# A change to a kernel

A Trainium2 kernel in raw Bass. Each change is traced through the code before it is run; then its result is given, and at the end why.

## The inputs

The reference program's inputs, by name, type and shape:

~~~text
x: float32 [6250, 256]
src: int32 [206250]
dst: int32 [206250]
L0_gnn_W: float32 [256, 256]
L0_gnn_attn_l: float32 [4, 64]
L0_gnn_attn_r: float32 [4, 64]
L0_gnn_bias: float32 [256]
L0_mix_Wq: float32 [256, 256]
L0_mix_bq: float32 [256]
L0_mix_Wk: float32 [256, 256]
L0_mix_bk: float32 [256]
L0_mix_Wv: float32 [256, 256]
L0_mix_bv: float32 [256]
L0_mix_Wo: float32 [256, 256]
L0_mix_bo: float32 [256]
L0_mix_W1: float32 [256, 1024]
L0_mix_b1: float32 [1024]
L0_mix_W2: float32 [1024, 256]
L0_mix_b2: float32 [256]
L0_mix_ln1_g: float32 [256]
L0_mix_ln1_b: float32 [256]
L0_mix_ln2_g: float32 [256]
L0_mix_ln2_b: float32 [256]
L0_ffn_router_w1: float32 [256, 128]
L0_ffn_router_b1: float32 [128]
L0_ffn_router_w2: float32 [128, 6]
L0_ffn_router_b2: float32 [6]
L0_ffn_expert_w1: float32 [6, 256, 256]
L0_ffn_expert_b1: float32 [6, 256]
L0_ffn_expert_w2: float32 [6, 256, 256]
L0_ffn_expert_b2: float32 [6, 256]
L0_ffn_expert_w3: float32 [6, 256, 256]
L0_ffn_expert_b3: float32 [6, 256]
~~~

## The kernel

This version passes the check below. Parts that the changes do not touch are left out, as marked.

~~~python
from contextlib import ExitStack
import concourse.bass as bass
from concourse import mybir
N, D, E, H, HD = 6250, 256, 206250, 4, 64
P = 125
NT = N // P
TE = 128
PAIR = 2
NP = -(-E // (TE * PAIR))
EPAD = NP * PAIR * TE
BATCH = 4
BODY = 4
SLOTS = BATCH * BODY
SB = BATCH // PAIR
ROUNDS = -(-(NP + NT) * PAIR // SLOTS)
CH = -(-(ROUNDS * SLOTS // PAIR + 4) // 128)
ROW = D + H
NCB = NT + 1
MH, MD = 8, 32
FF = 1024
RH = 128
NE = 6
MT = 2
NJ = NT // MT
# ... lines 25 to 30 stand in the diff
KLOADS = 4
WLOADS = 31
WSPREAD = 20
WEXT_LINKS = 8
PACK = 64
NPACK = (CH * 128 - 2) // 4
BATCHES = ROUNDS * BODY
DEPTH = 4
PASS = 6
TRIPLES = -(-(NT + DEPTH - 1) // 2)
assert N == NT * P and NP == 2 * HALF and NT == AU * AR and AR % 2 == 0 and 2 * PASS == 3 * BODY and NT % 2 == 0
assert KV_ROUNDS + 3 * TRIPLES == ROUNDS - 1
class Chain:
    def __init__(self, engine, semaphore):
        self.engine, self.semaphore, self.base, self.n = engine, semaphore, 0, 0
    def start(self, base):
        self.base, self.n = base, 0
    def __call__(self, instruction):
        self.issue(instruction)
        self.wait()
    def issue(self, instruction):
        self.n += 1
        instruction.then_inc(self.semaphore, 1)
    def wait(self):
        self.engine.wait_ge(self.semaphore, self.base + self.n)
def unpack(packed, digit):
    value = packed // PACK ** digit if digit else packed
    return (value % PACK if digit < 3 else value).with_bounds(min_val=0, max_val=NT)
def mixer_batch(triple, half, s):
    n = half * PASS + s
    return KV_ROUNDS + triple * 3 + n // BODY, n % BODY
def active(i):
    return [b for b in range(DEPTH) if not isinstance(i, int) or 0 <= i - b < NT]
def parts(*sizes, end):
    at, slices = 0, []
    for size in sizes:
        size = -(-size // 8) * 8
        slices.append(slice(at, at + size))
        at += size
    return slices + [slice(at, end)]
def past(engine, semaphore, value):
    if not isinstance(value, int) or value > 0:
        engine.wait_ge(semaphore, value)
def gps_layer(nc, x, src, dst, gW, attn_l, attn_r, gbias, Wq, bq, Wk, bk, Wv, bv, Wo, bo, W1, b1, W2, b2,
# ... lines 75 to 82 left out
    xn_d = nc.dram_tensor("xn_d", (N, D), fp32, kind="Internal").ap()
    xT_d = nc.dram_tensor("xT_d", (NT * 128, 2 * P), fp32, kind="Internal").ap()
    base_d = nc.dram_tensor("base_d", (N, D), fp32, kind="Internal").ap()
    blk_d = nc.dram_tensor("blk_d", (1, CH * 128), i32, kind="Internal").ap()
# ... lines 87 to 89 left out
    with ctx:
# ... lines 91 to 95 left out
        ones = sb("ones", [128, 128])
# ... lines 97 to 108 left out
        xin = sb("xin", [P, 2, AU, D], fp32, stage)
        xT = sb("xT", [128, 2, AU, 2 * P], fp32, stage)
        fe = sb("fe", [P, 2, AU, ROW], fp32, stage)
        sg = sb("sg", [128, CH, PAIR * TE], i32, stage)
        dg = sb("dg", [128, CH, PAIR * TE], i32, stage)
        stage.close()
        acc = sb("acc", [P, NCB * ROW])
        x_part, xT_part, fe_part, step_part, rest_part = parts(
            2 * AU * D, 2 * AU * 2 * P, 2 * AU * ROW, 2 * CH * PAIR * TE, end=NCB * ROW)
# ... lines 118 to 132 left out
        srct = sb("srct", [128, CH * 128, PAIR], i32, edge)
        dstt = sb("dstt", [128, CH * 128, PAIR], fp32, edge)
        blk = sb("blk", [1, CH * 128 + SB], i32, edge)
# ... lines 136 to 139 left out
        first = sb("first", [1, NP], i32, tables)
        pos = sb("pos", [1, 2, NP], fp32, tables)
        step = sb("step", [128, CH], fp32, tables)
        below = sb("below", [128, HALF], fp32, tables)
# ... lines 144 to 151 left out
        S = sb("S", [128, BODY, BATCH, P], fp32, edge)
        ST = sb("ST", [128, 2, BATCH * TE], bf16, edge)
        arg = sb("arg", [128, 3, BATCH, H], fp32, edge)
        xn = sb("xn", [P, 2, AU, D], fp32, early)
        stat = sb("stat", [P, AU, 6], fp32, early)
        mv = sb("mv", [P, AU, 2], fp32, early)
        rstd = sb("rstd", [P, 2, AU], fp32, early)
        count = sb("count", [128, 2, CH], fp32, early)
        tpair = sb("tpair", [128, 4, CH], fp32, early)
        tpi = sb("tpi", [128, 2, CH], i32, early)
# ... lines 162 to 197 left out
        bank = [ctx.enter_context(nc.psum_tensor(f"bank{i}", [128, 512], fp32)) for i in range(8)]
        s_turn = sem("s_turn")
        s_const = sem("s_const")
# ... lines 201 to 204 left out
        s_first = sem("s_first")
        s_tab = sem("s_tab")
        s_pos = sem("s_pos")
        s_tpe = sem("s_tpe")
        s_pack = sem("s_pack")
        s_tix = sem("s_tix")
        s_tg = [sem(f"s_tg{i}") for i in range(CH)]
# ... lines 212 to 214 left out
        s_blk = sem("s_blk")
# ... lines 216 to 218 left out
        s_xn = sem("s_xn")
        s_xns = [sem(f"s_xns{i}") for i in range(2)]
# ... lines 221 to 296 left out
        m_f = sem("m_f")
        m_fT = sem("m_fT")
        m_fe = sem("m_fe")
        m_r = sem("m_r")
        m_rr = sem("m_rr")
        m_l = sem("m_l")
        m_lm = sem("m_lm")
        m_le = sem("m_le")
        m_d = sem("m_d")
        m_de = sem("m_de")
        m_wt = sem("m_wt")
        m_wT = sem("m_wT")
        m_we = sem("m_we")
        m_bb = sem("m_bb")
        m_c = sem("m_c")
        m_cl = sem("m_cl")
        m_s = sem("m_s")
        m_h1 = sem("m_h1")
        m_h1r = sem("m_h1r")
        m_h1l = sem("m_h1l")
        m_h2 = sem("m_h2")
        m_h2r = sem("m_h2r")
        m_h2l = sem("m_h2l")
        m_o = sem("m_o")
        m_oa = sem("m_oa")
        m_st = sem("m_st")
        m_ch = sem("m_ch")
        block = ctx.enter_context(nc.Block())
        def settle(engine):
            engine.sem_inc(s_turn, 1)
        @block.sync
        def _(sp):
            with nc.allow_non_contiguous_dma("first destination of each pair, biases by partition"):
                sp.dma_start(first[:, :], dst2[:, 0:1].rearrange("t e -> e t")).then_inc(s_first, 16)
            gl = [(wext[:, :, 0:D], gW.rearrange("(c p) n -> p c n", p=128)),
                  (lr[:, 0, :], attn_l.rearrange("h d -> (h d)").partition_broadcast(128)),
                  (lr[:, 1, :], attn_r.rearrange("h d -> (h d)").partition_broadcast(128))]
            for to, of in gl:
                sp.dma_start(to, of).then_inc(s_gload, 16)
            def blocks_of(dram, r, p):
                return dram[ds(r * (AU * p), AU * p), :].rearrange("(u p) n -> p u n", p=p)
            def load_x(i, v):
                past(sp, s_xn, (i * 2 + v - 1) * AU)
# ... lines 340 to 355 stand in the diff
            for v in range(2):
                store_normed(AR // 2 - 1, v)
            vectors = [(rows[:, n, :], v.partition_broadcast(128)) for n, v in
                       enumerate([bk, bv, bo, b2, g1, be1, g2, be2, gbias])]
            kl = [(wkv[:, :, 0:D], Wk.rearrange("(c p) n -> p c n", p=128)),
                  (wkv[:, :, D:2 * D], Wv.rearrange("(c p) n -> p c n", p=128))] + vectors[0:2]
            wl = vectors[2:]
            wl += [(wq[:, :, :], Wq.rearrange("(c p) n -> p c n", p=128)),
                   (wo[:, :, :], Wo.rearrange("(c p) n -> p c n", p=128)),
                   (r1[:, :, :], rw1.rearrange("(c p) n -> p c n", p=128)),
                   (r2[:, :], rw2), (e3b[:, :], eb3),
                   (rb2r[:, :], rb2.partition_broadcast(128))]
            for c in range(2):
                wl += [(w1[:, c, :], W1[c * 128:(c + 1) * 128, :]),
                       (w2[:, c * 4:(c + 1) * 4, :],
                        W2[c * (FF // 2):(c + 1) * (FF // 2), :].rearrange("(c p) n -> p c n", p=128))]
            for e in range(0, NE, 2):
                wl += [(to[:, e:e + 2, :, :], of[e:e + 2].rearrange("e (c p) n -> p e c n", p=128))
                       for to, of in ((x1, ew1), (x2, ew2), (x3, ew3))]
            nl = [(bqc[:, :], bq.rearrange("(c p) -> p c", p=128)),
                  (b1c[:, :], b1.rearrange("(c p) -> p c", p=128)),
                  (rb1c[:, :], rb1.rearrange("(c p) -> p c", p=128)),
                  (eb1c[:, :, :], eb1.rearrange("e (c p) -> p e c", p=128)),
                  (eb2c[:, :, :], eb2.rearrange("e (c p) -> p e c", p=128))]
            assert len(wl) + len(nl) == WLOADS and len(kl) == KLOADS
            for to, of in kl:
                sp.dma_start(to, of).then_inc(s_kload, 16)
            for v in range(2):
                sp.wait_ge(s_xts[v], 16 * (AR // 2))
                sp.wait_ge(s_xns[v], 16 * (AR // 2))
            sp.wait_ge(s_nt, 1)
            def load_kv(i):
                for u in range(2):
                    past(sp, s_kmm[u], i)
                    sp.dma_start(xm[:, u, :], xT_d[ds((i * 2 + u) * 128, 128), :]).then_inc(s_kx[u], 16)
            for i in range(WSPREAD):
                load_kv(i)
                sp.wait_ge(s_kmm[1], i + 1)
                with nc.allow_non_contiguous_dma("biases by partition"):
                    for to, of in (wl + nl)[i::WSPREAD]:
                        sp.dma_start(to, of).then_inc(s_wload, 16)
            with sp.Fori(WSPREAD, KV_ROUNDS) as i:
                load_kv(i)
            sp.wait_ge(s_kmm[0], KV_ROUNDS)
            def load_xm(m):
                past(sp, s_pq, m)
                sp.dma_start(xm[:, 0, :], xT_d[ds(m * 128, 128), :]).then_inc(s_xm, 16)
            def load_xr(m):
                past(sp, s_res, m)
                sp.dma_start(xr[:, :], xn_d[ds(m * P, P), :]).then_inc(s_xr, 16)
            def store_base(m):
                sp.wait_ge(s_o, m + 1)
                sp.dma_start(base_d[ds(m * P, P), :], ob[:, :]).then_inc(s_os, 16)
# ... lines 409 to 415 left out
            with sp.Fori(0, NT - 4) as i:
# ... lines 417 to 419 left out
            load_xr(NT - 1)
            for m in range(NT - 4, NT):
                store_base(m)
            sp.wait_ge(s_os, 16 * NT)
            def load_base(j):
                sp.wait_ge(m_x, j)
                for to, of in ((mx, x), (mq, xn_d), (mb, base_d)):
                    sp.dma_start(to[:, :, :], of[ds(j * MT * P, MT * P), :].rearrange("(s p) n -> p s n", p=P)
                                 ).then_inc(m_b, 16)
            def store_out(j):
                sp.wait_ge(m_oa, MT * NE * (j + 1))
                rows_of_tile = acc[:, ds(j * (MT * ROW), MT * ROW)].rearrange("p (s n) -> p s n", n=ROW)
                sp.dma_start(out[ds(j * MT * P, MT * P), :].rearrange("(s p) n -> p s n", p=P),
                             rows_of_tile[:, :, 0:D]).then_inc(m_st, 16)
            sp.wait_ge(s_acc, SB * (BATCHES + 1))
            load_base(0)
            load_base(1)
            with sp.Fori(0, NJ - 2) as j:
# ... lines 438 to 441 left out
            sp.wait_ge(m_st, 16 * NJ)
        @block.gpsimd
        def _(pool):
            pool.memset(ident[:, :], 0.0).then_inc(s_const, 1)
            pool.wait_ge(s_const, 1)
            pool.affine_select(out=ident[:, :], in_=ident[:, :], compare_op=ALU.not_equal, fill=1.0, base=0,
                               pattern=[[-1, 128]], channel_multiplier=1).then_inc(s_const, 1)
            pool.iota(iota[:, :], [[1, P]], base=0, channel_multiplier=0,
                      allow_small_or_imprecise_dtypes=True).then_inc(s_const, 1)
            pool.iota(pos[:, 1, :], [[1, NP]], base=0, channel_multiplier=0,
                      allow_small_or_imprecise_dtypes=True).then_inc(s_const, 1)
            pool.iota(step[:, :], [[128, CH]], base=0, channel_multiplier=1,
                      allow_small_or_imprecise_dtypes=True).then_inc(s_const, 1)
            pool.memset(acc[:, rest_part], 0.0).then_inc(s_az, 1)
            pool.wait_ge(s_tix, 1)
            def edge_rows(c):
                at_pair = bass.IndirectOffsetOnAxis(ap=tpi[:, 0, c:c + 1], axis=0)
                pool.indirect_dma_start(sg[:, c, :], None, src2, at_pair).then_inc(s_tg[c], 16)
                pool.indirect_dma_start(dg[:, c, :], None, dst2, at_pair).then_inc(s_tg[c], 16)
            for c in range(CH // 2):
                edge_rows(c)
            for c in range(CH // 2, CH):
                pool.wait_ge(s_xn, (c - CH // 2 + 1) * 2 * AU)
                edge_rows(c)
            pool.wait_ge(s_xn, NT)
            pool.memset(acc[:, x_part], 0.0).then_inc(s_az, 1)
            pool.wait_ge(s_f, NT)
            for v in range(2):
                pool.wait_ge(s_xts[v], 16 * (AR // 2))
            pool.memset(acc[:, xT_part], 0.0).then_inc(s_az, 1)
            for v in range(2):
                pool.wait_ge(s_fes[v], 16 * (AR // 2))
# ... lines 474 to 482 left out
            with pool.Fori(0, ROUNDS - 1) as k:
# ... lines 484 to 487 left out
            def base_rows(j):
# ... lines 489 to 491 left out
                for s in range(MT):
                    pc.issue(pool.tensor_tensor(mb[:, s, :], mb[:, s, :], rows[0:P, G2, :], ALU.mult))
                for s in range(MT):
                    pc.issue(pool.tensor_tensor(mx[:, s, :], mx[:, s, :], mq[:, s, :], ALU.add))
                pc.wait()
                for s in range(MT):
                    pc.issue(pool.tensor_tensor(mb[:, s, :], mb[:, s, :], rows[0:P, E2, :], ALU.add))
                pc.wait()
                for s in range(MT):
                    pc.issue(pool.tensor_tensor(mx[:, s, :], mx[:, s, :], mb[:, s, :], ALU.add))
            def graph_rows(j):
                past(pool, m_x, j)
                settle(pool)
                for s in range(MT):
                    sums = acc[:, ds((j * MT + s) * ROW, ROW)]
                    pc.issue(pool.tensor_tensor(mf[:, s, :].rearrange("p (h d) -> p h d", h=H),
                                          sums[:, 0:D].rearrange("p (h d) -> p h d", h=H),
                                          sums[:, D:ROW].unsqueeze(2).to_broadcast([P, H, HD]), ALU.mult))
                pc.wait()
                for s in range(MT):
                    pc(pool.tensor_tensor(mf[:, s, :], mf[:, s, :], rows[0:P, GB, :], ALU.add))
# ... lines 513 to 515 left out
            def rows_before_experts(j):
                settle(pool)
                for s in range(MT):
                    pc.issue(pool.tensor_scalar(mf[:, s, :], mf[:, s, :], 0.0, -1.0, ALU.max, ALU.add))
                pc.wait()
                for s in range(MT):
                    pc.issue(pool.tensor_tensor(mf[:, s, :], mf[:, s, :], mx[:, s, :], ALU.add))
# ... lines 523 to 525 left out
                for s in range(MT):
                    last = pool.tensor_tensor(acc[:, ds((j * MT + s) * ROW, D)], mf[:, s, :], me[:, s, :], ALU.add)
# ... lines 528 to 533 left out
            with pool.Fori(1, NJ) as j:
# ... lines 535 to 538 left out
        def _(act):
# ... lines 540 to 542 left out
            def block_T(i, v, u):
                act.wait_ge(s_xt[v], i * AU + u + 1)
# ... lines 545 to 547 left out
            def features(i, v, u):
                t = (i * 2 + v) * AU + u
# ... lines 550 to 555 left out
            def first_round(i, v, last=False):
                r = i * 2 + v
                block_T(i, v, 0)
                for u in range(AU):
                    if u + 1 < AU:
                        block_T(i, v, u + 1)
                    else:
                        act.wait_ge(s_xte, (r + 1) * AU)
                        act.dma_start(xT_d[ds(r * (AU * 128), AU * 128), :].rearrange("(u p) n -> p u n", p=128),
                                      xT[:, v, :, :]).then_inc(s_xts[v], 16)
                    if u == AU // 2 and not last:
                        deviations(r + 1)
                    features(i, v, u)
                act.wait_ge(s_fe, (r + 1) * AU)
                act.dma_start(feat_d[ds(r * (AU * P), AU * P), :].rearrange("(u p) n -> p u n", p=P),
                              fe[:, v, :, :]).then_inc(s_fes[v], 16)
            act.wait_ge(s_vconst, 1)
            deviations(0)
            with act.Fori(0, AR // 2 - 1) as i:
                for v in range(2):
                    first_round(i, v)
            first_round(AR // 2 - 1, 0)
            first_round(AR // 2 - 1, 1, last=True)
# ... lines 579 to 592 left out
            act.wait_ge(s_tf, CH)
            zero_sums(step_part)
            act.wait_ge(s_tc, CH)
            for bt in range(BODY):
                indices(bt, 0)
            for v in range(2):
                act.wait_ge(s_fes[v], 16 * (AR // 2))
# ... lines 600 to 616 left out
            with act.Fori(0, KV_ROUNDS) as i:
# ... lines 618 to 691 left out
            with act.Fori(2, NT // 2) as triple:
                two_passes(triple)
            for triple in range(NT // 2, TRIPLES):
# ... lines 695 to 752 left out
                            elu_exp(j + 1, s)
                    if e == 2:
                        if ahead:
                            row_deviations(j + 1)
                        weights_T(j)
                    if ahead:
                        if e == 3:
                            router_hidden(j + 1)
                        if e == 5:
                            router_exps(j + 1)
            def weights_high(e):
                for layer, w in enumerate((x1, x2, x3)):
                    act.activation(xh[layer][:, e, :, :], w[:, e, :, :], ACT.Copy).then_inc(m_xh, 1)
            act.wait_ge(s_acc, SB * (BATCHES + 1))
            for e in range(4):
                weights_high(e)
            for s in range(MT):
                elu_exp(0, s)
            for e in range(4, NE):
                weights_high(e)
            row_deviations(0)
            rows_T(0)
            place(0)
            router_hidden(0)
            router_exps(0)
            relus(0, 0, 0)
            tile_of_experts(0, True)
            with act.Fori(1, NJ - 1) as j:
                tile_of_experts(j, True)
            tile_of_experts(NJ - 1, False)
        @block.vector
        def _(dve):
            dve.memset(ones[:, :], 1.0)
            dve.memset(zero[:, :], 0.0)
            dve.memset(eps[:, :], EPS)
            dve.memset(nodes[:, :, :], 0.0)
            dve.memset(blk[:, 0:SB], 0)
            dve.memset(kvbd[:, :, :], 0.0).then_inc(s_vconst, 1)
            tab = Chain(dve, s_tab)
            dve.wait_ge(s_gload, 48)
            for c in range(2):
                for a in range(2):
                    tab(dve.tensor_tensor(prod[:, a, :], wext[:, c, 0:D], lr[:, a, :], ALU.mult))
# ... lines 796 to 820 stand in the diff
                ch.start(r * (AU + 1))
                dve.wait_ge(s_xin[v], (i + 1) * 16)
                for u in range(AU):
                    ch.issue(dve.bn_stats(stat[:, u, :], xin[:, v, u, :]))
                ch.wait()
                settle(dve)
                for u in range(AU):
                    last = dve.bn_aggr(mv[:, u, :], stat[:, u, :])
                last.then_inc(s_mv, 1)
                dve.wait_ge(s_sd, r + 1)
                ch(dve.reciprocal(rstd[:, 1, :], rstd[:, 0, :]))
                dve.wait_ge(s_xns[v], i * 16)
                dve.wait_ge(s_xt[v], i * AU)
                for u in range(AU):
                    dve.tensor_scalar(xn[:, v, u, :], xin[:, v, u, :], mv[:, u, 0:1], rstd[:, 1, u:u + 1],
                                      ALU.subtract, ALU.mult).then_inc(s_xn, 1)
            def edges_as_floats(c):
                dve.wait_ge(s_tg[c], 32)
                if c >= 2:
                    dve.wait_ge(s_tt, c - 1)
                dve.tensor_copy(sf[:, c % 2, :], sg[:, c, :])
                dve.tensor_scalar(df[:, c % 2, :], dg[:, c, :], tpair[:, 2, c:c + 1], None, ALU.subtract
                                  ).then_inc(s_tf, 1)
            def edge_columns(c):
                dve.wait_ge(s_tt, c + 1)
                dve.tensor_copy(srct[:, c * 128:(c + 1) * 128, :].rearrange("p s u -> p u s"),
                                bank[2 + c % 2][:, 0:PAIR * 128].rearrange("p (u s) -> p u s", u=PAIR))
# ... lines 848 to 857 stand in the diff
                for which in range(2):
                    more = digits[which][:, :, 3] if digit == 2 else packf[:, which, :]
                    pch(dve.scalar_tensor_tensor(out=packf[:, which, :], in0=more, scalar=float(PACK),
                                                 in1=digits[which][:, :, digit], op0=ALU.mult, op1=ALU.add))
            pch(dve.tensor_copy(pack[:, :, :], packf[:, :, :]))
            for c in range(CHUNK_ROUNDS):
                r = AR - CHUNK_ROUNDS + c
                first_round(r // 2, r % 2)
                if c:
                    edge_columns(c - 1)
                edges_as_floats(c)
            for c in range(CHUNK_ROUNDS, CH):
                edges_as_floats(c)
                edge_columns(c - 1)
            edge_columns(CH - 1)
            nch = Chain(dve, s_nch)
            dve.wait_ge(s_fe, NT)
            nch(dve.tensor_reduce(gmax[0:P, 0:H], nodes[:, 0:NT, 0:H].rearrange("p t h -> p h t"), AX, ALU.max))
            dve.memset(gmax[0:P, 4:5], 0.0).then_inc(s_gm, 1)
            dve.wait_ge(s_gm, 2)
            nch(dve.tensor_reduce(gmax[0:H, 5:6], bank[2][0:H, 0:P], AX, ALU.max))
            dve.tensor_scalar(gmax[0:H, 8:8 + H], ident[0:H, 0:H], gmax[0:H, 5:6], None, ALU.mult).then_inc(s_gm, 1)
            dve.wait_ge(s_gm, 4)
            nch(dve.tensor_copy(gmax[0:P, 12:16], bank[2][0:P, 256:256 + H]))
            one = ntmp[:, 0, :].rearrange("p (t h) -> p t h", h=2 * H)
            two = ntmp[:, 1, :].rearrange("p (t h) -> p t h", h=2 * H)
            nch(dve.tensor_tensor(one[:, :, 0:H], nodes[:, :, H:2 * H],
                                  gmax[0:P, 12:16].unsqueeze(1).to_broadcast([P, NCB, H]), ALU.add))
            nch(dve.tensor_copy(nodes[:, :, 0:H], nodes[:, :, H:2 * H]))
            nch(dve.scalar_tensor_tensor(out=nodes[:, :, H:2 * H], in0=one[:, :, 0:H], scalar=0.2,
                                         in1=one[:, :, 0:H], op0=ALU.mult, op1=ALU.max))
            flat = nodes[:, :, :].rearrange("p t h -> p (t h)")
            nch(dve.tensor_copy(nodep[:, 0, :], flat))
            nch(dve.tensor_tensor(ntmp[:, 0, :], flat, nodep[:, 0, :], ALU.subtract))
            nch(dve.tensor_copy(nodep[:, 1, :], ntmp[:, 0, :]))
            nch(dve.tensor_tensor(ntmp[:, 1, :], ntmp[:, 0, :], nodep[:, 1, :], ALU.subtract))
            dve.tensor_copy(nodep[:, 2, :], ntmp[:, 1, :]).then_inc(s_nt, 1)
            dve.wait_ge(s_nt, 1)
            def one_hots(n, ring):
                columns = dstt[:, ds(n * SB, SB), :].rearrange("p s u -> p (s u)")
                dve.tensor_tensor(S[:, ring, :, :], iota[:, :].unsqueeze(1).to_broadcast([128, BATCH, P]),
                                  columns.unsqueeze(2).to_broadcast([128, BATCH, P]), ALU.is_equal
                                  ).then_inc(s_S, 1)
            def packed(pair):
                return dve.value_load(pack[0:1, 0, ds(pair, 1)], min_val=0, max_val=PACK ** 4 - 1)
            def add_sum(n, q, at_sum):
# ... lines 904 to 907 left out
                dve.tensor_tensor(acc[:, ds(at_sum, ROW)], bank[2 + q][0:P, 0:ROW],
                                  acc[:, ds(at_sum, ROW)], ALU.add).then_inc(s_acc, 1)
            zch = Chain(dve, s_zch)
            def exponents(n, bt, rounds, sums=((), ())):
# ... lines 912 to 918 left out
                zch.issue(dve.tensor_tensor(arg[:, 0, :, :], slots[:, :, D:ROW], er[:, :, 0:H], ALU.add))
# ... lines 920 to 922 left out
                zch(dve.scalar_tensor_tensor(out=arg[:, 1, :, :], in0=arg[:, 0, :, :], scalar=0.2,
                                             in1=arg[:, 0, :, :], op0=ALU.mult, op1=ALU.max))
                dve.tensor_tensor(arg[:, 2, :, :], arg[:, 1, :, :], er[:, :, H:2 * H], ALU.subtract
                                  ).then_inc(s_arg, 1)
            def messages(n, bt):
# ... lines 928 to 930 left out
                dve.tensor_tensor(features, features,
                                  slots[:, :, D:ROW].unsqueeze(3).to_broadcast([128, BATCH, H, HD]), ALU.mult
# ... lines 933 to 952 left out
            dve.wait_ge(s_blk, 32)
            dve.wait_ge(s_tc, CH)
            for n in range(BODY - 1):
                one_hots(n, n)
            for v in range(2):
                dve.wait_ge(s_xns[v], 16 * (AR // 2))
# ... lines 959 to 964 left out
            def keys_in(i, u):
# ... lines 966 to 969 left out
                dve.tensor_tensor(vb[:, u, :, 0:128], bank[4][0:P, D:2 * D].rearrange("p (c n) -> p c n", c=2),
                                  rows[0:P, BV, :].rearrange("p (c n) -> p c n", c=2), ALU.add)
                kch(dve.tensor_tensor(kb[:, u, :], bank[4][0:P, 0:D], rows[0:P, BK, :], ALU.add))
                dve.tensor_scalar(ke[:, u, :], kb[:, u, :], 0.0, None, ALU.min).then_inc(s_km, 1)
            def keys_phi(i, u):
                dve.wait_ge(s_ke, i * 2 + u + 1)
                dve.scalar_tensor_tensor(out=kb[:, u, :], in0=kb[:, u, :], scalar=0.0, in1=ke[:, u, :],
                                         op0=ALU.max, op1=ALU.add).then_inc(s_kp, 1)
            with dve.Fori(0, KV_ROUNDS) as i:
# ... lines 979 to 999 left out
            def queries_phi(m):
                dve.wait_ge(s_qe, m + 1)
                dve.scalar_tensor_tensor(out=qb[:, :, :], in0=qb[:, :, :], scalar=0.0, in1=qe[:, :, :],
                                         op0=ALU.max, op1=ALU.add).then_inc(s_qp, 1)
            def attention(m):
# ... lines 1005 to 1009 left out
                mch(dve.tensor_scalar(z.rearrange("p (c h) -> p c h", c=2), both[:, :, 128:128 + H], 1e-6, None,
                                      ALU.add))
                mch(dve.reciprocal(z, z))
                dve.tensor_tensor(at[:, :].rearrange("p (c h d) -> p c h d", c=2, h=H),
                                  both[:, :, 0:128].rearrange("p c (h d) -> p c h d", h=H),
                                  z.rearrange("p (c h) -> p c h", c=2).unsqueeze(3).to_broadcast([P, 2, H, MD]),
                                  ALU.mult).then_inc(s_at, 1)
# ... lines 1017 to 1028 left out
            def first_residual(m):
                dve.wait_ge(s_po, m + 1)
                dve.wait_ge(s_xr, (m + 1) * 16)
                dve.tensor_tensor(res[:, 0, :], bank[5][0:P, 0:D], xr[:, :], ALU.add).then_inc(s_res, 1)
                moments(0, m, 16, s_mv1)
            def first_norm(m):
# ... lines 1035 to 1037 left out
                nln(dve.scalar_tensor_tensor(out=res[:, 0, :], in0=res[:, 0, :], scalar=zs[:, 16:17],
                                             in1=rows[0:P, G1, :], op0=ALU.subtract, op1=ALU.mult))
                dve.scalar_tensor_tensor(out=y[:, 0, :], in0=res[:, 0, :], scalar=zs[:, 22:23],
                                         in1=rows[0:P, E1, :], op0=ALU.mult, op1=ALU.add).then_inc(s_y, 1)
            def result(m):
                past(dve, s_os, m * 16)
                dve.tensor_scalar(ob[:, :], res[:, 1, :], zs[:, 18:19], zs[:, 23:24],
                                  ALU.subtract, ALU.mult).then_inc(s_o, 1)
            def second_residual(m):
# ... lines 1047 to 1049 left out
                dve.tensor_tensor(res[:, 1, :], bank[6][0:P, 0:D], y[:, 1, :], ALU.add).then_inc(s_r2, 1)
# ... lines 1051 to 1080 left out
            with dve.Fori(2, NT // 2) as triple:
                two_passes(triple)
            for triple in range(NT // 2, TRIPLES):
# ... lines 1084 to 1102 left out
            def norm_rows(j):
# ... lines 1104 to 1106 left out
                for s in range(MT):
                    last = dve.tensor_scalar(mn[:, s, :], acc[:, ds(at_rows(j, s), D)], mw[:, s, 0, 0:1],
                                             mw[:, s, 1, 1:2],
                                             ALU.subtract, ALU.mult)
                last.then_inc(m_f, 1)
            def logits_low(j):
                dve.wait_ge(m_l, j + 1)
                logits = bank[2][0:P, 0:MT * 8].rearrange("p (s n) -> p s n", s=MT)[:, :, 0:NE]
                mc(dve.tensor_tensor(mw[:, :, 2, 0:NE], logits,
                                     rb2r[0:P, :].unsqueeze(1).to_broadcast([P, MT, NE]), ALU.add))
                mc(dve.tensor_reduce(mw[:, :, 1, 2:3].rearrange("p s n -> p (s n)"), mw[:, :, 2, 0:NE], AX, ALU.max))
                dve.tensor_tensor(mw[:, :, 2, 0:NE], mw[:, :, 2, 0:NE],
                                  mw[:, :, 1, 2:3].to_broadcast([P, MT, NE]), ALU.subtract).then_inc(m_lm, 1)
            def probabilities(j):
                dve.wait_ge(m_le, j + 1)
                mc(dve.tensor_reduce(mw[:, :, 1, 3:4].rearrange("p s n -> p (s n)"), mw[:, :, 3, 0:NE], AX, ALU.add))
                mc(dve.reciprocal(mw[:, :, 1, 4:5], mw[:, :, 1, 3:4]))
                mc(dve.tensor_tensor(mw[:, :, 3, 0:NE], mw[:, :, 3, 0:NE],
                                     mw[:, :, 1, 4:5].to_broadcast([P, MT, NE]), ALU.mult))
            def top_two(j):
# ... lines 1127 to 1133 left out
                dve.tensor_tensor(mw[:, :, 7, 0:1], mw[:, :, 4, 1:2], mw[:, :, 4, 0:1], ALU.subtract
# ... lines 1135 to 1137 left out
            def routing_weights(j):
                dve.wait_ge(m_de, j + 1)
                mc.issue(dve.tensor_scalar(mw[:, :, 8, 1:2], mw[:, :, 8, 0:1], 1.0, None, ALU.add))
# ... lines 1141 to 1147 left out
                mc(dve.tensor_tensor(mw[:, :, 8, 3:4], mw[:, :, 8, 0:1], mw[:, :, 8, 2:3], ALU.mult))
                for r in range(2):
                    mc.issue(dve.tensor_tensor(mw[:, :, 11 + r, 0:NE], mw[:, :, 11 + r, 0:NE],
                                               mw[:, :, 8, 2 + r:3 + r].to_broadcast([P, MT, NE]), ALU.mult))
                mc.wait()
                past(dve, m_wT, j)
                dve.tensor_tensor(wt[:, :, :], mw[:, :, 11, 0:NE], mw[:, :, 12, 0:NE], ALU.add).then_inc(m_wt, 1)
                dve.wait_ge(m_wt, j + 1)
            def add_biases(j):
# ... lines 1157 to 1159 left out
                dve.tensor_tensor(tile, tile, bank[7][0:P, 0:MT * D].rearrange("p (s n) -> p s n", n=D), ALU.add
                                  ).then_inc(m_s, 1)
                dve.wait_ge(m_s, j + 1)
            def add_expert(j, e):
                dve.wait_ge(m_o, j * NE + e + 1)
                for s in range(MT):
# ... lines 1166 to 1168 left out
                    dve.scalar_tensor_tensor(out=rows_so_far, in0=bank[5 + e % 2][0:P, s * D:(s + 1) * D],
                                             scalar=wt[:, s, e:e + 1], in1=rows_so_far,
                                             op0=ALU.mult, op1=ALU.add).then_inc(m_oa, 1)
            def rows_low(j):
                dve.wait_ge(m_c, j + 1)
                dve.tensor_tensor(ms[:, 1, :, :], mfT[:, :, :], ms[:, 0, :, :], ALU.subtract).then_inc(m_cl, 1)
            def hidden_low(j, e, layer):
                dve.wait_ge((m_h1r, m_h2r)[layer], j * NE + e + 1)
                dve.tensor_tensor(hs[:, layer, e % 2, 1, :, :], hid[:, layer, :, :], hs[:, layer, e % 2, 0, :, :],
                                  ALU.subtract).then_inc((m_h1l, m_h2l)[layer], 1)
            def weights_low(e):
                for layer, w in enumerate((x1, x2, x3)):
                    dve.wait_ge(m_xh, e * 3 + layer + 1)
                    dve.tensor_tensor(xl[layer][:, e, :, :], w[:, e, :, :], xh[layer][:, e, :, :], ALU.subtract
                                      ).then_inc(m_xl, 1)
            def tile_of_experts(j, ahead, first=False):
                for e in range(NE):
# ... lines 1186 to 1200 left out
                    if e == 0 and not first:
# ... lines 1202 to 1204 left out
                    if ahead:
                        if e == 2:
                            norm_rows(j + 1)
                        if e == 5:
                            logits_low(j + 1)
                    if e >= 1:
                        add_expert(j, e - 1)
            dve.wait_ge(s_acc, SB * (BATCHES + 1))
            sums_of_weights = acc[:, :].rearrange("p (t n) -> p t n", n=ROW)[:, 0:NT, D:ROW]
            mc(dve.tensor_scalar(sums_of_weights, sums_of_weights, 1e-37, None, ALU.max))
            dve.reciprocal(sums_of_weights, sums_of_weights).then_inc(m_rc, 1)
            mc(dve.memset(mw[:, :, 3, :], -1.0))
            weights_low(0)
            dve.wait_ge(m_b, 48)
            for s in range(MT):
                mc.issue(dve.tensor_tensor(mb[:, s, :], mb[:, s, :], rows[0:P, G2, :], ALU.mult))
            for s in range(MT):
                mc.issue(dve.tensor_tensor(mx[:, s, :], mx[:, s, :], mq[:, s, :], ALU.add))
            mc.wait()
            for s in range(MT):
                mc.issue(dve.tensor_tensor(mb[:, s, :], mb[:, s, :], rows[0:P, E2, :], ALU.add))
            mc.wait()
            for s in range(MT):
                dve.tensor_tensor(mx[:, s, :], mx[:, s, :], mb[:, s, :], ALU.add).then_inc(m_bs, 1)
            for e in range(1, 4):
                weights_low(e)
            row_moments(0)
            norm_rows(0)
            weights_low(4)
            rows_low(0)
            logits_low(0)
            weights_low(5)
            hidden_low(0, 0, 0)
            before = mc.n
            tile_of_experts(0, True, first=True)
            links = mc.n - before
            with dve.Fori(1, NJ - 1) as j:
                mc.start(before + j * links)
                tile_of_experts(j, True)
            mc.start(before + (NJ - 1) * links)
            tile_of_experts(NJ - 1, False)
            add_expert(NJ - 1, NE - 1)
        @block.tensor
# ... lines 1248 to 1258 stand in the diff
                pe.wait_ge(s_xn, t + 1)
                past(pe, s_xte, t - 1 if u >= 2 else r * AU)
                for c in range(2):
                    last = pe.transpose(bank[4 + u % 2][:, c * P:(c + 1) * P], xn[:, v, u, c * 128:(c + 1) * 128],
                                        ident[0:P, 0:P])
                last.then_inc(s_xt[v], 1)
            def first_round(i, v):
                r = i * 2 + v
                block_T(r, v, 0)
                for u in range(AU):
                    t = r * AU + u
                    if u + 1 < AU:
                        block_T(r, v, u + 1)
                    pe.wait_ge(s_xte, t + 1)
                    past(pe, s_fe, t - 1 if u >= 2 else r * AU)
                    for c in range(2):
                        last = pe.matmul(bank[6 + u % 2][0:P, 0:ROW + H], xT[:, v, u, c * P:(c + 1) * P],
                                         wext[:, c, :], start=(c == 0), stop=(c == 1))
                    last.then_inc(s_f, 1)
            def edges_T(c):
                pe.wait_ge(s_tf, c + 1)
                if c >= 2:
                    pe.wait_ge(s_tc, c - 1)
                for n, rows_ in enumerate((sf, df)):
                    for u in range(PAIR):
                        q = n * PAIR + u
# ... lines 1285 to 1291 stand in the diff
                r = AR - CHUNK_ROUNDS + c
                first_round(r // 2, r % 2)
                edges_T(c)
            for c in range(CHUNK_ROUNDS, CH):
                edges_T(c)
            pe.wait_ge(s_gm, 1)
            pe.transpose(bank[2][0:H, 0:P], gmax[0:P, 0:H], ident[0:P, 0:P]).then_inc(s_gm, 1)
            pe.wait_ge(s_gm, 3)
            pe.matmul(bank[2][0:P, 256:256 + H], ones[0:H, 0:P], gmax[0:H, 8:8 + H], start=True, stop=True
                      ).then_inc(s_gm, 1)
            def transposes(n, ring):
                pe.wait_ge(s_S, n + 1)
                for j in range(BATCH):
                    last = pe.transpose(bank[0][0:P, j * TE:(j + 1) * TE], S[:, ring, j, :], ident[:, :])
                last.then_inc(s_st, 1)
            def packed(pair):
                return pe.value_load(pack[0:1, 1, ds(pair, 1)], min_val=0, max_val=PACK ** 4 - 1)
            def logits(n, par, blocks):
                pe.wait_ge(s_ste, n + 1)
                for q, at_node in enumerate(blocks):
                    for j in range(q * PAIR, (q + 1) * PAIR):
                        for part in range(3):
                            last = pe.matmul(bank[1][:, j * 2 * H:(j + 1) * 2 * H],
                                             ST[0:P, par, j * TE:(j + 1) * TE],
                                             nodep[:, part, ds(at_node, 2 * H)],
                                             start=(part == 0), stop=(part == 2))
                last.then_inc(s_er, 1)
            ahead = {}
            def edges(k, bt, last=False, beside=()):
                n = k * BODY + bt
                if not last or bt + 1 < BODY:
                    now = packed(k * 2) if bt == 0 else ahead[0]
                    at_nodes = [pe.snap(unpack(now, (bt + 1) % 2 * SB + q) * (2 * H)) for q in range(SB)]
                    pe.wait_ge(s_arg, n + 1)
                    logits(n + 1, (bt + 1) % 2, at_nodes)
                if not last or bt + 2 < BODY:
                    pe.wait_ge(s_ste, n + 2)
                    transposes(n + 2, (bt + 2) % BODY)
                for product, *which in beside:
                    product(*which)
                if bt == 0 or (bt == 2 and not last):
                    ahead[0] = packed(k * 2 + bt // 2 + 1)
                pe.wait_ge(s_msg, n + 1)
# ... lines 1335 to 1343 left out
            pe.wait_ge(s_blk, 32)
# ... lines 1345 to 1368 left out
            with pe.Fori(0, KV_ROUNDS) as i:
# ... lines 1370 to 1398 left out
            def project(m):
# ... lines 1400 to 1402 left out
                last = pe.matmul(bank[5][0:P, 0:D], ones[0:1, 0:P], rows[0:1, BO, :], start=False, stop=True)
# ... lines 1404 to 1422 left out
            def second_layer(m, half):
# ... lines 1424 to 1426 left out
                if half:
                    last = pe.matmul(bank[6][0:P, 0:D], ones[0:1, 0:P], rows[0:1, B2, :], start=False, stop=True)
# ... lines 1429 to 1456 left out
            with pe.Fori(2, NT // 2) as triple:
                two_passes(triple)
            for triple in range(NT // 2, TRIPLES):
# ... lines 1460 to 1521 left out
            def tile_of_experts(j, ahead, first=False):
                for e in range(NE):
                    if first and 4 <= e + 1 < NE:
# ... lines 1525 to 1536 left out
                    elif not first:
# ... lines 1538 to 1545 left out
            pe.wait_ge(s_os, 16 * NT)
# ... lines 1547 to 1551 left out
            tile_of_experts(0, True, first=True)
            with pe.Fori(1, NJ - 1) as j:
# ... lines 1554 to 1579 left out
~~~

## The check

Each version is built for the chip and then run in the instruction-level simulator with its race detector on. The run must end, and the outputs must be finite and agree with the reference within bounds. A version can fail by a data race, a semaphore race, a deadlock, NaN or inf, wrong values, a read of memory that it has not written, or a refusal by the build. The simulator fills memory that was never written with NaN and refuses most reads of bytes that still belong to an earlier tile.

## Change 1, to the kernel above

~~~diff
--- before.py
+++ after.py
@@ -25,6 +25,7 @@
 EPS = 1e-5
 AU = 5
 AR = NT // AU
+TABLE_ROUNDS = 4
 CHUNK_ROUNDS = 4
 HALF = NP // 2
 KV_ROUNDS = NT // 2
@@ -340,16 +341,20 @@
                 sp.dma_start(xin[:, v, :, :], blocks_of(x, i * 2 + v, P)).then_inc(s_xin[v], 16)
             load_x(0, 0)
             load_x(0, 1)
+            def store_normed(i, v):
+                r = i * 2 + v
+                sp.wait_ge(s_xn, (r + 1) * AU)
+                sp.dma_start(blocks_of(xn_d, r, P), xn[:, v, :, :]).then_inc(s_xns[v], 16)
+            for i in range(TABLE_ROUNDS // 2):
+                for v in range(2):
+                    load_x(i + 1, v)
+                    store_normed(i, v)
             sp.wait_ge(s_tix, 1)
             with nc.allow_non_contiguous_dma("steps from partitions to a row"):
                 sp.dma_start(blk_d[0, :].rearrange("(c p) -> p c", p=128), tpi[:, 1, :]).then_inc(s_blk, 16)
             sp.wait_ge(s_blk, 16)
             sp.dma_start(blk[:, SB:], blk_d[:, :]).then_inc(s_blk, 16)
-            def store_normed(i, v):
-                r = i * 2 + v
-                sp.wait_ge(s_xn, (r + 1) * AU)
-                sp.dma_start(blocks_of(xn_d, r, P), xn[:, v, :, :]).then_inc(s_xns[v], 16)
-            with sp.Fori(0, AR // 2 - 1) as i:
+            with sp.Fori(TABLE_ROUNDS // 2, AR // 2 - 1) as i:
                 for v in range(2):
                     load_x(i + 1, v)
                     store_normed(i, v)
@@ -796,25 +801,27 @@
                     tab(dve.tensor_reduce(wext[:, c, D + a * H:D + (a + 1) * H],
                                           prod[:, a, :].rearrange("p (h d) -> p h d", h=H), AX, ALU.add))
             assert tab.n == WEXT_LINKS
-            dve.wait_ge(s_first, 16)
-            tab(dve.tensor_copy(pos[:, 0, :], first[:, :]))
-            tab(dve.tensor_scalar(pos[:, 0, :], pos[:, 0, :], 0.5, 1.0 / P, ALU.add, ALU.mult))
-            tab(dve.tensor_scalar(first[:, :], pos[:, 0, :], -0.5, None, ALU.add))
-            dve.wait_ge(s_const, 5)
-            dve.tensor_tensor(pos[:, 0, :], first[:, :], pos[:, 1, :], ALU.add).then_inc(s_pos, 1)
-            dve.wait_ge(s_tpe, 1)
-            for c in range(CH):
+            def pair_positions():
+                dve.wait_ge(s_first, 16)
+                tab(dve.tensor_copy(pos[:, 0, :], first[:, :]))
+                tab(dve.tensor_scalar(pos[:, 0, :], pos[:, 0, :], 0.5, 1.0 / P, ALU.add, ALU.mult))
+                tab(dve.tensor_scalar(first[:, :], pos[:, 0, :], -0.5, None, ALU.add))
+                dve.wait_ge(s_const, 5)
+                dve.tensor_tensor(pos[:, 0, :], first[:, :], pos[:, 1, :], ALU.add).then_inc(s_pos, 1)
+            def count_pairs(c):
+                dve.wait_ge(s_tpe, 1)
                 for b in range(2):
                     tab(dve.tensor_scalar(below[:, :], bank[b][:, 0:HALF], step[:, c:c + 1], 0.0,
                                           ALU.is_le, ALU.add, accum_out=count[:, b, c:c + 1]))
-            tab(dve.scalar_tensor_tensor(out=tpair[:, 0, :], in0=count[:, 0, :], scalar=-1.0, in1=count[:, 1, :],
-                                         op0=ALU.add, op1=ALU.add))
-            tab(dve.tensor_scalar(tpair[:, 0, :], tpair[:, 0, :], 0.0, None, ALU.max))
-            tab(dve.tensor_tensor(tpair[:, 1, :], step[:, :], tpair[:, 0, :], ALU.subtract))
-            tab(dve.tensor_scalar(tpair[:, 1, :], tpair[:, 1, :], float(NT), None, ALU.min))
-            tab(dve.tensor_scalar(tpair[:, 2, :], tpair[:, 1, :], float(P), None, ALU.mult))
-            tab(dve.tensor_copy(tpi[:, 0, :], tpair[:, 0, :]))
-            dve.tensor_copy(tpi[:, 1, :], tpair[:, 1, :]).then_inc(s_tix, 1)
+            def steps():
+                tab(dve.scalar_tensor_tensor(out=tpair[:, 0, :], in0=count[:, 0, :], scalar=-1.0, in1=count[:, 1, :],
+                                             op0=ALU.add, op1=ALU.add))
+                tab(dve.tensor_scalar(tpair[:, 0, :], tpair[:, 0, :], 0.0, None, ALU.max))
+                tab(dve.tensor_tensor(tpair[:, 1, :], step[:, :], tpair[:, 0, :], ALU.subtract))
+                tab(dve.tensor_scalar(tpair[:, 1, :], tpair[:, 1, :], float(NT), None, ALU.min))
+                tab(dve.tensor_scalar(tpair[:, 2, :], tpair[:, 1, :], float(P), None, ALU.mult))
+                tab(dve.tensor_copy(tpi[:, 0, :], tpair[:, 0, :]))
+                dve.tensor_copy(tpi[:, 1, :], tpair[:, 1, :]).then_inc(s_tix, 1)
             ch = Chain(dve, s_ach)
             def first_round(i, v):
                 r = i * 2 + v
@@ -848,10 +855,18 @@
                 dve.tensor_copy(dstt[:, c * 128:(c + 1) * 128, :].rearrange("p s u -> p u s"),
                                 bank[2 + c % 2][:, PAIR * 128:2 * PAIR * 128].rearrange("p (u s) -> p u s", u=PAIR)
                                 ).then_inc(s_tc, 1)
-            with dve.Fori(0, (AR - CHUNK_ROUNDS) // 2) as i:
+            first_round(0, 0)
+            pair_positions()
+            for r in range(1, TABLE_ROUNDS):
+                first_round(r // 2, r % 2)
+                for c in range(CH)[r - 1::TABLE_ROUNDS - 1]:
+                    count_pairs(c)
+            steps()
+            with dve.Fori(TABLE_ROUNDS // 2, (AR - CHUNK_ROUNDS) // 2) as i:
                 for v in range(2):
                     first_round(i, v)
             pch = Chain(dve, s_pack)
+            dve.wait_ge(s_blk, 32)
             digits = [blk[:, first_step:first_step + 4 * NPACK].rearrange("p (n q) -> p n q", q=4)
                       for first_step in (0, SB)]
             for digit in (2, 1, 0):
@@ -1248,11 +1263,6 @@
         def _(pe):
             pe.wait_ge(s_vconst, 1)
             pe.wait_ge(s_const, 5)
-            pe.wait_ge(s_pos, 1)
-            for b in range(2):
-                last = pe.matmul(bank[b][:, 0:HALF], ones[0:1, :], pos[:, 0, b * HALF:(b + 1) * HALF],
-                                 start=True, stop=True)
-            last.then_inc(s_tpe, 1)
             pe.wait_ge(s_tab, WEXT_LINKS)
             def block_T(r, v, u):
                 t = r * AU + u
@@ -1285,7 +1295,14 @@
                         last = pe.transpose(bank[2 + c % 2][:, q * 128:(q + 1) * 128],
                                             rows_[:, c % 2, u * TE:(u + 1) * TE], ident[:, :])
                 last.then_inc(s_tt, 1)
-            with pe.Fori(0, (AR - CHUNK_ROUNDS) // 2) as i:
+            first_round(0, 0)
+            pe.wait_ge(s_pos, 1)
+            for b in range(2):
+                last = pe.matmul(bank[b][:, 0:HALF], ones[0:1, :], pos[:, 0, b * HALF:(b + 1) * HALF],
+                                 start=True, stop=True)
+            last.then_inc(s_tpe, 1)
+            first_round(0, 1)
+            with pe.Fori(1, (AR - CHUNK_ROUNDS) // 2) as i:
                 for v in range(2):
                     first_round(i, v)
             for c in range(CHUNK_ROUNDS):
~~~

### Trace

1. The hunks in order.
   - Constants: adds `TABLE_ROUNDS = 4`.
   - SP: `store_normed` is defined earlier. Two static trips of load and store now run before `s_tix`, and the loop becomes `Fori(2, 4)`. Touches `xin`, `xn`, `xn_d`, `s_xin`, `s_xns`, `s_xn`, `s_tix`, `s_blk`.
   - DVE: the table code becomes `pair_positions`, `count_pairs`, `steps`. Touches `first`, `pos`, `below`, `count`, `tpair`, `tpi`, banks 0 and 1, `s_tab`, `s_pos`, `s_tpe`, `s_tix`.
   - DVE: four static rounds are interleaved with these, then `Fori(2, 3)`, and a new `dve.wait_ge(s_blk, 32)` stands before the packing.
   - PE: the two position matmuls move from the start to after round 0. Rounds 0 and 1 are static, then `Fori(1, 3)`.

2. Sizes. NT = 50, AU = 5, AR = 10, and NP = ceil(206250/256) = 806, so HALF = 403. ROUNDS = ceil(856·2/16) = 107, and CH = ceil(860/128) = 7. One matmul writes 403·4 = 1612 bytes, within a 2048-byte bank.

3. Round coverage. DVE runs r = 0..3 statically, then i = 2 (r = 4, 5), then r = 6..9 in the chunk loop: ten rounds. PE runs 0, 1, then i = 1, 2 (r = 2..5), then 6..9: ten. SP loads i+1 = 1, 2 statically and 3, 4 in the loop, with 0 at the start. It stores 0, 1, then 2, 3, then 4 afterwards. `s_xns[v]` ends at 80 = 16·(AR//2), which later waits expect.

4. Does the slice count every chunk once? `range(7)[0::3]` is 0, 3, 6, `[1::3]` is 1, 4, and `[2::3]` is 2, 5. All seven columns of `count` for both b are written before `steps()`, each through `tab`, which waits on completion. `steps` therefore reads no unwritten column.

5. Could the first static DVE round be illegal? It calls `dve.wait_ge(s_xns[v], i * 16)` and `dve.wait_ge(s_xt[v], i * AU)` with the integer 0. The basic memcpy example in raw Bass issues `gpsimd.wait_ge(dma_sem, i*32)` from a Python loop at i = 0, so a zero wait is an ordinary form. `ch.start(0)` sets an integer base, and six links per round (five stats, one reciprocal) match `r * (AU + 1)`: r = 1 starts at 6 and r = 4 at 24.

6. Deadlock at the start? ACT runs `deviations(0)`, which DVE's round 0 `s_mv` increment precedes (the body of `deviations` is left out). DVE writes five `xn` tiles, so `s_xn` = 5. `pair_positions` waits `s_first` 16 (SP's first DMA) and `s_const` 5. Pool issues all five constant increments before its `s_tix` wait. Nothing here waits on PE.

7. ACT round 0 reaches `deviations(1)` at u = 2, before `features(…, 2)`. DVE gives `s_mv` = 2 in its round 1, after `pair_positions` and before any `s_tpe` wait. ACT continues, PE finishes round 0 (last waits `s_xte` 5, `s_fe` 3), sees `s_pos` 1 and raises `s_tpe`. DVE enters `count_pairs(0)` only after round 1's `xn`. Had the count preceded round 1, PE would have waited on ACT and ACT on DVE; this order avoids the cycle.

8. Round 2. DVE waits `s_xin[0]` ≥ 32. SP's `load_x(1, 0)` waits `s_xn` ≥ 5, already met. DVE waits `s_xns[0]` ≥ 16 from `store_normed(0, 0)` and `s_xt[0]` ≥ 5 from PE round 0. ACT's `deviations(2)` in its round 1 needs `s_mv` 3, whose only new predecessor is `s_tpe`, already raised by PE. Round 3 needs `s_sd` 4 from ACT's round 2, fed by DVE's round 2 tiles and PE's loop trip i = 1. It closes.

9. SP before `s_tix`. Trip i = 1 issues `load_x(2, 0)` at `s_xn` ≥ 15, `store_normed(1, 0)` at 15, and `load_x(2, 1)` and `store_normed(1, 1)` at 20. DVE reaches 20 in r = 3 with nothing from `s_tix`. Then `steps()` raises `s_tix`, SP stores `blk_d` and loads `blk`, and proceeds. DVE's r = 4, 5 use loads already issued; r = 6 needs `load_x(3, 0)`, which comes after the `s_blk` 16 wait, itself fed by `s_tix`. No cycle.

10. Can a wait be met by the wrong increment? The `s_xin[0]` increment to 48 belongs to `load_x(2, 0)`, gated by `s_xn` 15, which DVE raises after its wait for 32. `s_xns[0]` reaches 32 only after `s_xn` 15, beyond the wait for 16. `s_blk` 16 is complete before the second DMA on it is issued. PE's `s_tab` ≥ 8 counts only the weight links, since links 9 onwards come after them in the chain.

11. Buffer reuse. `load_x(2, 0)` overwrites `xin[:, 0]` when `s_xn` is 15, so round 2's reads are finished. `xn[:, 0]` is rewritten in round 2 after the store's full 16.

12. Is the packing still ordered with `blk`? The DMA into `blk[:, SB:]` is no longer followed by an input load that DVE awaits in rounds 4 and 5. The Trainium skill's DMA page states that DMAs on one queue do not complete in order and that only the full semaphore count shows landed data. `dve.wait_ge(s_blk, 32)` stands before the first `pch`, and 32 requires both DMAs. The memset of `blk[:, 0:SB]` precedes on DVE. The digits reach index 2 + 892 = 894, inside 898. This closes the suspected race.

13. PSUM. PE writes banks 0 and 1 once; DVE reads after `s_tpe`, raised by the last matmul. The Trainium skill's TensorE page has matmuls completing in program order, so both are complete. Concurrent rounds use banks 4 to 7, and `edges_T` uses 2 and 3, as the PSUM page's rule by bank requires. Later users of banks 0 and 1 start from `s_S`, raised by DVE after all counts. The matmul's fp32 operands `ones[0:1, :]` and `pos` both start at partition 0.

14. Aliasing. `tables` buffers (3224 + 6448 + 28 + 1612 = 11312 bytes) now live alongside `xn`, `stat`, `mv`, `rstd`, `xin`, `xT` and `fe`. The stage buffers lie under `acc`, apart from `tables`. Where `tables` is closed, and what lies in lines 144 to 151, is left out; an overlap with `xn` cannot be read from the printed lines. Of the printed `edge` buffers, `S`, `dstt` and `srct` are written only after `steps`.

15. Consumers of the results. Pool reads `tpi[:, 0, :]` after `s_tix`, and that copy was waited for by `tab` before the last copy. `tpair[:, 2, :]` is likewise chained before `edges_as_floats`. The `s_xn` waits in Pool's gather loop lie at 10, 20, 30, 40, all reached without Pool's gathers, since DVE first waits on `s_tg` after round 6, at `s_xn` = 35. There `edges_as_floats(0)` needs only chunk 0, and chunk 3 needs `s_xn` 10. Chunk 6 needs 40, reached in round 7, and is consumed after round 9. No stall.

16. Weighing. Every moved wait has a producer ahead of it, and no printed buffer loses its order. The riskiest new access is the packing's read of `blk`, closed by `dve.wait_ge(s_blk, 32)`; the remaining doubt is the unseen placement of `tables`. The forecast is that the version passes.

Verdict before the run: it passes the check (chance of passing: 86 in 100).

### Result

The version passed the check.

## Why change 1 passed

A near version failed with a data race:

~~~text
RaceCondition: Single-core race (core 0)
READ(blk) without proper synchronization with prior op WRITE(blk) that updates s_blk to 32, but this READ only waited on s_blk >= 0. The prior op is SDMA packets on HWDGE queue of SP (qSPDynamicHW) engines 0 (#15 on engine 0).
Prior Instruction I-77 :  SP DMACopy wait:S[s_blk]>=16 out=[dt.int32@blk_set+2:[[898, 1], [1, 896]]] in=[dt.int32@blk_d_set:[[896, 1], [1, 896]]] queue=qSPDynamicHW mode=Copy oob_is_err=True cce_op=AluOpType.bypass single_packet=False ant_dge_precooked=True  update:S[s_blk]+=16
[cut]
~~~

From that version to this one:

~~~diff
--- before.py
+++ after.py
@@ -867,4 +867,5 @@
                     first_round(i, v)
             pch = Chain(dve, s_pack)
+            dve.wait_ge(s_blk, 32)
             digits = [blk[:, first_step:first_step + 4 * NPACK].rearrange("p (n q) -> p n q", q=4)
                       for first_step in (0, SB)]
~~~

The weak place is the packing's read of `blk`. SP now issues `load_x(1, …)` and `load_x(2, …)` before `sp.wait_ge(s_tix, 1)`. DVE's rounds 4 and 5 therefore await input loads issued ahead of `sp.dma_start(blk[:, SB:], blk_d[:, :])`. The next load, `load_x(3, 0)`, is awaited only in round 6, after the packing.

`dve.wait_ge(s_blk, 32)` keeps it right. The first DMA brings `s_blk` to 16. The second is issued after `sp.wait_ge(s_blk, 16)`, so 32 requires both in full.

The near version lacks just that line. Its message blames I-77, the SP DMACopy into `blk` that brings `s_blk` to 32, and says the READ "only waited on s_blk >= 0". The printed part does not name the reader; it is likely the first packing instruction.

The kernel before the change had no such wait either. There the input loads of rounds 2 to 5 were issued after the `blk` DMA and awaited through `s_xin`. Likely their strongly ordered increments on engine 0, which the message names, covered it.

The deciding rule is a skill page's: only the full completion count shows that a DMA's data has landed. The message applies it to `s_blk`.

On a chip. No chip run of this version is shown, and a pass in the simulator leaves that open.

The trace in hindsight. The forecast was right. Step 12 decided it: it noticed that no input load awaited in rounds 4 and 5 follows the `blk` DMA, and closed the race with the wait for 32.

Step 15 is false in saying that Pool's waits at 10, 20, 30 and 40 are "all reached without Pool's gathers". Round 6 ends at `s_xn` = 35, and DVE then waits for chunk 0's gathers before round 7, so 40 does need them. Nothing stalls, because chunk 0 is issued after `s_tix` with no `s_xn` wait.

Step 6 leaned on the left-out body of `deviations`, and step 14 left the placement of `tables` open. The pass settles both for the simulator.

To carry over. When loads are moved ahead of another DMA on the same queue, check each reader of that DMA's destination for its own wait on the full count, since an awaited later load may have been its only order.
